# A change to a kernel

A Trainium2 kernel in raw Bass. Each change is traced through the code before it is run; then its result is given, and at the end why.

## The inputs

From the reference program:

~~~python
kernel_name = 'mk_adj_seq_d1_adj_128_027991'
_drawn_inputs = setup_inputs
def setup_inputs(seed: int = 0):
    np.random.seed(seed)
    _w = jnp.asarray
    def _rec_inputs():
        import jax
        import jax.numpy as jnp
        _gk = jax.random.key(seed)
        x = -0.003407 + 1.001 * jax.random.normal(jax.random.fold_in(_gk, 1), (3327, 128), jnp.float32)
        _a = jax.random.bernoulli(jax.random.fold_in(_gk, 2), 0.00120228, (3327, 3327))
        adj = _a.astype(jnp.int32)
        return x, adj
    x, adj = _rec_inputs()
    def _L0_gnn_setup():
        import jax, jax.numpy as jnp
        import numpy as np
        LAYER_IDX = 2
        T = 5
        K = 2
        EXP_DILATION = False
        QUANTILES = (0.25, 0.5, 0.75)
        SELF_RATIO = 0.5
        USE_SELF = True
        RESIDUAL = True
        key = jax.random.key(seed)
        kx, ka, kw = jax.random.split(key, 3)
        N, D = (1024, 128)
        x = jax.random.normal(kx, (N, D), dtype=jnp.float32)
        A = (jax.random.uniform(ka, (N, N)) < 0.05).astype(jnp.int32)
        W = jax.random.normal(kw, (D, D), dtype=jnp.float32) / np.sqrt(D).astype(np.float32)
        b = jnp.zeros((D,), dtype=jnp.float32)
        return {'x': x, 'A': A, 'W': W, 'b': b}
    _L0_gnn_all = _L0_gnn_setup()
    _L0_gnn_in = {k: v for k, v in _L0_gnn_all.items() if k in ('W', 'b', )}
    del _L0_gnn_all
    return {
        "x": x,
        "adj": adj,
        "L0_gnn_W": _L0_gnn_in["W"],
        "L0_gnn_b": _L0_gnn_in["b"],
    }
def setup_inputs(seed=0):
    import zlib
    import numpy as np
    out = dict(_drawn_inputs(seed))
    spreads = {'L0_gnn_b': (0.0, 0.1)}
    factors = {}
    for name, (base, spread) in spreads.items():
        noise = np.random.default_rng([zlib.crc32(name.encode()), seed]).standard_normal(out[name].shape)
        drawn = base * np.exp(spread * noise) if base else spread * noise
        out[name] = jnp.asarray(drawn.astype(out[name].dtype))
    for name, factor in factors.items():
        out[name] = (out[name] * factor).astype(out[name].dtype)
    return out
~~~

## The kernel

This version passes the check below. Parts that the changes do not touch are left out, as marked.

~~~python
from contextlib import ExitStack
import concourse.bass as bass
import numpy as np
from concourse import mybir
F32 = mybir.dt.float32
BF16 = mybir.dt.bfloat16
I32 = mybir.dt.int32
U32 = mybir.dt.uint32
ALU = mybir.AluOpType
ACT = mybir.ActivationFunctionType
AX = mybir.AxisListType
P = 128
D = 128
NT = 26
NP = NT * P
BLOCKS = ((0, 3), (3, 6), (6, 9), (9, 12), (12, 15), (15, 18), (18, 22), (22, 26))
NB = len(BLOCKS)
PAIRS = 3
ALONE = 2 * PAIRS
LAST = NB - 1
HALF = 64
OUT_OF_CLASS = 512
SPACE = 32
RING = 6
IN_FLIGHT = 3
STRIPS = 4
SW = NP // STRIPS
HW = SW // 2
QW = SW // 4
QSTEP = 256
ID_BITS = 10
KEYS = 8
MID = 16
LASTCODE = (1 << (ID_BITS + STRIPS - 1)) + (1 << ID_BITS) - 1
TABLE = LASTCODE + 1 - (1 << ID_BITS)
DUMMY = NP
NDUMMY = NB * P + MID
ROWS = DUMMY + NDUMMY
BIG = float(np.finfo(np.float32).max)
THIRD_HALF = float(np.float32(0.5) * np.float32(1.0 / 3.0))
UNIT = float(1 << ID_BITS)
WIDE = 4
LISTING = (6, 12, 18, 22, 24)
EARLY = BLOCKS[3][1]
def block_of(t):
    return next(b for b, (first, end) in enumerate(BLOCKS) if first <= t < end)
def last_tile(b):
    return BLOCKS[b][1] - 1
def rows_of(b):
    return (BLOCKS[b][1] - BLOCKS[b][0]) * P
def build(nc, N, x_table, xT_in, adj, wT_in, b, flag_rows, out):
    with ExitStack() as ctx:
        def sb(name, shape, dt):
            return ctx.enter_context(nc.sbuf_tensor(name, shape, dt))
        def psum(name, shape, dt=F32):
            return ctx.enter_context(nc.psum_tensor(name, shape, dt))
        def sem(name):
            return ctx.enter_context(nc.semaphore(name))
# ... lines 59 to 71 left out
        before = sb("before", [P, P], BF16)
# ... lines 73 to 101 left out
        removed = sb("removed", [P, 2, 8], F32)
        keys = sb("keys", [P, 2, 8], F32)
        found = sb("found", [P, 2, 8], F32)
        n_found = sb("n_found", [P, 2], F32)
        halves = sb("halves", [P, 2], F32)
        row_sum = sb("row_sum", [P, 2], F32)
# ... lines 108 to 111 left out
        valid = sb("valid", [P, NB], F32)
        idx_a = sb("idx_a", [P, 4], U32)
        idx_b = [sb(f"idx_b{i}", [P, KEYS], U32) for i in range(2)]
        idx_s = [sb(f"idx_s{i}", [P, KEYS], U32) for i in range(2)]
        is_mid = sb("is_mid", [P, NB], BF16)
        hot_mid = sb("hot_mid", [P, NB, MID], F32)
        gath_a = sb("gath_a", [P, 4, D], F32)
        gath_b = [sb(f"gath_b{i}", [P, KEYS, D], F32) for i in range(2)]
        gath_s = [sb(f"gath_s{i}", [P, KEYS, D], F32) for i in range(2)]
# ... lines 121 to 201 left out
        s_step = sem("vector_step")
# ... lines 203 to 216 left out
        s_mrec = sem("mid_rows_collected")
        s_idx_a = sem("indices_a_ready")
        s_idx_b = sem("indices_b_ready")
        s_idx_s = sem("indices_alone_ready")
        s_rows = sem("rows_of_slots_ready")
# ... lines 222 to 224 left out
        s_pads = sem("pads_written")
        s_gath_a = sem("rows_a_gathered")
        s_gath_b = [sem(f"rows_b_gathered{i}") for i in range(2)]
        s_gath_s = [sem(f"rows_alone_gathered{i}") for i in range(2)]
# ... lines 229 to 267 left out
            def load(t):
                if t >= RING:
                    sp.wait_ge(s_sq, t - RING + 1)
                if t >= IN_FLIGHT:
                    u = t - IN_FLIGHT
                    sp.wait_ge(s_adj[u % RING], 16 * (u // RING + 1))
                sp.dma_start(adj_ring[t % RING][:], adj[t * P:(t + 1) * P, :]).then_inc(s_adj[t % RING], 16)
            def write_out(u):
                first, end = BLOCKS[u]
                sp.wait_ge(s_res, u + 1)
                sp.dma_start(out[first * P:end * P, :].rearrange("(t p) d -> p t d", p=P),
                             res[u % 2][:, 0:end - first, :]).then_inc(s_out[u], 16)
# ... lines 280 to 312 left out
                    with sp.If(is_slow > 0):
                        sp.dma_start(a_row[:, 0:N], adj[bass.ds(r, 1), 0:N].broadcast_to([P, N])).then_inc(s_ra, 16)
                        sp.wait_ge(s_ro, 1)
                        sp.sem_clear(s_ro)
                        sp.dma_start(out[bass.ds(r, 1), :].rearrange("a d -> d a"), out_col[:],
                                     allow_slow_non_contiguous=True).then_inc(s_rw, 16)
                        sp.wait_ge(s_rw, 16)
                        sp.sem_clear(s_rw)
            for u in range(LAST):
                sp.wait_ge(s_out[u], 16)
            sp.wait_ge(s_out[LAST], 32)
            sp.wait_ge(s_scat, 16)
        @block.gpsimd
        def _(pool):
            steps = [0]
            def step(ins):
                steps[0] += 1
                ins.then_inc(s_pool_step, 1)
                pool.wait_ge(s_pool_step, steps[0])
            def numbers(ap, pattern, base, by_partition):
                return nc.gpsimd.iota(ap, pattern, base=base, channel_multiplier=by_partition,
                                      allow_small_or_imprecise_dtypes=True)
            step(nc.gpsimd.memset(ones_bf[:], 1.0))
            step(nc.gpsimd.affine_select(out=before[:], in_=ones_bf[:], compare_op=ALU.is_gt, fill=0.0, base=0,
                                         pattern=[[1, P]], channel_multiplier=-1))
            nc.gpsimd.affine_select(out=before[:], in_=before[:], compare_op=ALU.not_equal, fill=float(-OUT_OF_CLASS),
                                    base=0, pattern=[[1, P]], channel_multiplier=-1)
            numbers(slot_code[:], [[1, P]], -OUT_OF_CLASS, 0)
            nc.gpsimd.memset(classes[:, BLOCKS[ALONE][0]:NT, :], 0.0)
            nc.gpsimd.memset(unit_rows[:], 1.0 / UNIT)
            step(nc.gpsimd.memset(word_no[:], 0.0))
            numbers(word_no[0:1, :], [[QSTEP, 4], [0, QW]], 0, 0)
            step(numbers(word_no[SPACE:SPACE + 1, :], [[0, 4], [1, QW]], 0, 0))
            numbers(meta[:, :, 1], [[P, NT]], 0, 0)
            step(numbers(meta[:, :, 2], [[0, NT]], 0, 1))
            nc.gpsimd.sem_inc(s_const, 1)
            step(nc.gpsimd.memset(ident[:], 0.0))
            nc.gpsimd.affine_select(out=ident[:], in_=ident[:], compare_op=ALU.not_equal, fill=1.0, base=0,
                                    pattern=[[-1, P]], channel_multiplier=1)
            nc.gpsimd.memset(ones_f[:], 1.0)
            numbers(slot_no[:], [[1, MID]], 0, 0)
            for s in range(STRIPS):
                nc.gpsimd.memset(bit_mask[:, s:s + 1], (1 << (ID_BITS + s)) + (1 << ID_BITS) - 1)
            numbers(row_nos[:], [[1, WIDE * P]], 1, 0)
            numbers(row_base[:, 0:ALONE + 1], [[3 * P, ALONE + 1]], -1, 0)
            nc.gpsimd.memset(row_base[:, LAST:NB], float(BLOCKS[LAST][0] * P - 1))
            numbers(dummy_row[:], [[P, NB + 1]], DUMMY, 1)
            for s in range(2):
                nc.gpsimd.memset(pads[:, s, :], BIG if s % 2 else -BIG)
            nc.gpsimd.memset(gath_a[:], 0.0)
            for slots, filled in ((gath_b[0], 6), (gath_b[1], 6), (gath_s[0], 4), (gath_s[1], 4)):
                nc.gpsimd.memset(slots[:, 0:filled, :], 0.0)
                for s in range(filled, KEYS):
                    nc.gpsimd.memset(slots[:, s, :], BIG if s % 2 else -BIG)
            nc.gpsimd.memset(ones_i[:], 1)
            numbers(spread[:], [[1, 16], [0, 8]], 0, -1)
            step(numbers(part_i[:], [[0, 1]], 0, 1))
            nc.gpsimd.sem_inc(s_const, 1)
            def gather(slots, indices, k, landed):
                nc.gpsimd.indirect_dma_start(
                    slots[:, k, :], None, x_table, bass.IndirectOffsetOnAxis(ap=indices[:, k:k + 1], axis=0),
                    bounds_check=TABLE - 1, oob_is_err=False).then_inc(landed, 16)
            def gather_pair(j):
                pool.wait_ge(s_idx_a, j + 1)
                for k in range(4):
                    gather(gath_a, idx_a, k, s_gath_a)
                pool.wait_ge(s_idx_b, j + 1)
                if j >= 2:
                    pool.wait_ge(s_pads, j - 1)
                for k in range(KEYS):
                    gather(gath_b[j % 2], idx_b[j % 2], k, s_gath_b[j % 2])
            def gather_alone(i):
                pool.wait_ge(s_idx_s, i + 1)
                for k in range(KEYS):
                    gather(gath_s[i], idx_s[i], k, s_gath_s[i])
            for j in range(PAIRS):
                gather_pair(j)
            gather_alone(0)
            gather_alone(1)
            pool.wait_ge(s_midx, 1)
            pool.wait_ge(s_mpads, 1)
            for u in range(2):
                gather(mgath, midx, u, s_mgath)
            pool.wait_ge(s_sln, 1)
            n_slow = pool.value_load(slow_n[0:1, 0:1], min_val=0, max_val=N)
            pool.wait_ge(s_mrow, 1)
            pool.wait_ge(s_my, 1)
            for b in range(LAST):
                pool.wait_ge(s_out[b], 16)
            nc.gpsimd.indirect_dma_start(
                out, bass.IndirectOffsetOnAxis(ap=mrow[:], axis=0), my[:], None,
                bounds_check=ROWS - 1, oob_is_err=True, compute_op=ALU.add).then_inc(s_scat, 16)
            with pool.If(n_slow > 0):
                pool.wait_ge(s_slsc, 16)
                pool.wait_ge(s_slidx, 1)
                flags = flag_rows.rearrange("(r a) -> r a", a=1)
                for c in range(NB + 1):
                    n = P if c < NB else MID
                    nc.gpsimd.indirect_dma_start(
                        flags, bass.IndirectOffsetOnAxis(ap=flag_idx[0:n, c:c + 1], axis=0), ones_i[0:n, :], None,
                        bounds_check=ROWS - 1, oob_is_err=True).then_inc(s_slbad, 16)
                pool.wait_ge(s_slbad, 16 * (NB + 1))
        @block.scalar
        def _(act):
            def square(t):
                act.wait_ge(s_adj[t % RING], 16 * (t // RING + 1))
                if t >= RING:
                    act.wait_ge(s_w, t - RING + 1)
                with nc.allow_low_precision(reason="sums up to 256 are whole in bf16, larger ones stay large"):
                    nc.scalar.activation(sq_ring[t % RING][:], adj_ring[t % RING][:], ACT.Square,
                                         accum_out=meta[:, t, 0:1]).then_inc(s_sq, 1)
            def write_pads(j):
                act.wait_ge(s_first, j - 1)
                nc.scalar.activation(gath_b[j % 2][:, KEYS - 2:KEYS, :], pads[:], ACT.Copy).then_inc(s_pads, 1)
            def comb_copy(b):
                n = rows_of(b)
                act.wait_ge(s_combps, b + 1)
                if b >= 2:
                    act.wait_ge(s_outps, b - 1)
                nc.scalar.activation(comb[b % 2][:, 0:n], ps_comb[:, 0:n], ACT.Copy).then_inc(s_comb, 1)
            def out_copy(b):
                n = rows_of(b) // P
                act.wait_ge(s_outps, b + 1)
                if b >= 2:
                    act.wait_ge(s_out[b - 2], 16)
                nc.scalar.activation(res[b % 2][:, 0:n, :], ps_out[b % 2][:, 0:n * D].rearrange("p (t d) -> p t d", d=D),
                                     ACT.Copy).then_inc(s_res, 1)
            def find_spots(b):
                at = late_spots[:, b - 4, 0:rows_of(b)]
                act.wait_ge(s_rows, PAIRS if b < ALONE else b - PAIRS + 1)
                nc.scalar.activation(at, row_nos[:, 0:rows_of(b)], ACT.Square, bias=row_use[:, b:b + 1],
                                     scale=-1.0).then_inc(s_near, 1)
                act.wait_ge(s_near, b - 3)
                nc.scalar.activation(at, at, ACT.Relu, bias=ones_f[:, 0:1], scale=-1.0).then_inc(s_spots_late, 1)
            for u in range(2):
                act.wait_ge(s_vconst, 1)
                last = nc.scalar.activation(mgath[:, u, :], mid_pads[:], ACT.Copy)
            last.then_inc(s_mpads, 1)
            for t in range(NT):
                square(t)
                if t == 16:
                    write_pads(2)
                if t == 18:
                    comb_copy(0)
                if t == 21:
                    out_copy(0)
                    comb_copy(1)
            out_copy(1)
            comb_copy(2)
            find_spots(4)
            find_spots(5)
            out_copy(2)
            comb_copy(3)
            find_spots(6)
            out_copy(3)
            find_spots(7)
            comb_copy(4)
            comb_copy(5)
            out_copy(4)
            out_copy(5)
            comb_copy(6)
            out_copy(6)
            act.wait_ge(s_mT, 1)
            for sign in range(2):
                for u in range(2):
                    last = nc.scalar.activation(
                        mval[:, sign, :, u * 8:u * 8 + 8],
                        ps_mT[:, u * P:(u + 1) * P].rearrange("p (m s) -> p m s", s=8), ACT.Copy,
                        scale=-1.0 if sign else 1.0)
            last.then_inc(s_mval, 1)
            act.wait_ge(s_combps, NB)
            nc.scalar.activation(comb[LAST % 2][:, 0:P], ps_comb[:, 0:P], ACT.Copy).then_inc(s_comb, 1)
            act.wait_ge(s_yps, 1)
            nc.scalar.activation(y_sb[:], ps_y, ACT.Copy).then_inc(s_y, 1)
            act.wait_ge(s_myps, 1)
            nc.scalar.activation(my[:], ps_my, ACT.Copy).then_inc(s_my, 1)
            for h in range(2):
                act.wait_ge(s_outps, LAST + 1 + h)
                act.wait_ge(s_out[LAST - 2], 16)
                nc.scalar.activation(res[LAST % 2][:, 2 * h:2 * h + 2, :],
                                     ps_out[1 - h][:, 0:2 * D].rearrange("p (t d) -> p t d", d=D),
                                     ACT.Copy).then_inc(s_res, 1)
        @block.tensor
        def _(pe):
            def count_places(t):
                pe.wait_ge(s_class, t + 1)
                first, end = BLOCKS[block_of(t)]
                last = nc.tensor.matmul(ps_class[:, t, :], before[:], classes[:, t, :], start=(t == first),
                                        stop=True, skip_group_check=True)
                if t + 1 < end:
                    last = nc.tensor.matmul(ps_class[:, t + 1:end, :], ones_bf[:],
                                            classes[:, t:t + 1, :].broadcast_to([P, end - t - 1, 2]), start=False,
                                            stop=False, skip_group_check=True)
                last.then_inc(s_place, 1)
            def number_words(b):
                if b >= 2:
                    pe.wait_ge(s_wread, b - 1)
                for h in range(2):
                    part = slice(h * HW, (h + 1) * HW)
                    nc.tensor.matmul(ps_w[b % 2][h][:, 0:HW], unit_rows[:], word_no[:, part],
                                     start=True, stop=False, skip_group_check=True)
            def fill_words(t):
                b = block_of(t)
                end = t == last_tile(b)
# ... lines 517 to 527 left out
            def count_mid():
                pe.wait_ge(s_ismid, PAIRS + 2)
                for b in range(NB):
                    last = nc.tensor.matmul(ps_mid[:, b:b + 1], before[:], is_mid[:, b:b + 1], start=(b == 0),
                                            stop=True, skip_group_check=True)
                    if b < NB - 1:
                        last = nc.tensor.matmul(ps_mid[:, b + 1:NB], ones_bf[:],
                                                is_mid[:, b:b + 1].broadcast_to([P, NB - 1 - b]), start=False,
                                                stop=False, skip_group_check=True)
                last.then_inc(s_mplace, 1)
            def collect_mid():
                pe.wait_ge(s_mhot, 1)
                for b in range(NB):
                    last = nc.tensor.matmul(ps_mrec, hot_mid[:, b, :], rec[:, b, :], start=(b == 0), stop=(b == NB - 1))
                last.then_inc(s_mrec, 1)
# ... lines 543 to 575 left out
            def listed_part(b):
                first, end = BLOCKS[b]
                pe.wait_ge(s_comb, b + 1)
                for t in range(end - first):
                    last = nc.tensor.matmul(ps_out[b % 2][:, t * D:(t + 1) * D], comb[b % 2][:, t * P:(t + 1) * P],
                                            w_pool[:], start=False, stop=True, skip_group_check=True)
                last.then_inc(s_outps, 1)
            last_first, last_end = BLOCKS[LAST]
            def last_bank(t):
                return ps_out[1 - t // 2][:, t % 2 * D:t % 2 * D + D]
            def own_part_last():
                pe.wait_ge(s_res, LAST)
                for h in range(2):
                    nc.tensor.matmul(ps_out[1 - h][:, 0:2 * D], ones_bf[0:3 * SPACE, :],
                                     b_parts[:, 0:2, :].rearrange("p t d -> p (t d)"), start=True, stop=False,
                                     skip_group_check=True)
                for t in range(WIDE):
                    nc.tensor.matmul(last_bank(t), xT[:, (last_first + t) * P:(last_first + t + 1) * P], w_dense[:],
                                     start=False, stop=False, skip_group_check=True)
            def listed_part_last():
                pe.wait_ge(s_agg_s, 2)
                pe.wait_ge(s_comb, LAST)
                nc.tensor.transpose(ps_comb[:, 0:P], agg[:, LAST, :], ident[:]).then_inc(s_combps, 1)
                pe.wait_ge(s_comb, NB)
                nc.tensor.matmul(ps_y, comb[LAST % 2][:, 0:P], w_pool[:], start=True, stop=True).then_inc(s_yps, 1)
                pe.wait_ge(s_spots_late, 4)
                pe.wait_ge(s_y, 1)
                for t in range(WIDE):
                    nc.tensor.matmul(last_bank(t), late_spots[:, 3, t * P:(t + 1) * P], y_sb[:], start=False,
                                     stop=False, skip_group_check=True)
            def long_part():
                pe.wait_ge(s_mrow, 1)
                pe.wait_ge(s_my, 1)
                for t in range(WIDE):
                    last = nc.tensor.matmul(last_bank(t), mspots[:, t * P:(t + 1) * P], my[:], start=False, stop=True,
                                            skip_group_check=True)
                    if t % 2:
                        last.then_inc(s_outps, 1)
# ... lines 614 to 679 left out
        def _(dve):
            v = nc.vector
            steps = [0]
            def did(ins):
                steps[0] += 1
                ins.then_inc(s_step, 1)
                return steps[0]
            def need(n):
                dve.wait_ge(s_step, n)
            def step(ins):
                need(did(ins))
            def restart():
                dve.sem_clear(s_step)
                steps[0] = 0
# ... lines 694 to 714 left out
            step(v.tensor_scalar(mid_pads[:], pads[:, 1, :], sign_f[:, 0:1], None, ALU.mult))
            dve.sem_inc(s_vconst, 1)
            def class_rows(t):
                dve.wait_ge(s_sq, t + 1)
                b = block_of(t)
                n = meta[:, t, 0:1]
                if b < ALONE:
                    six = b % 2
                    did(v.tensor_scalar(classes[:, t, six:six + 1], n, 6.0, None, ALU.is_equal))
                    step(v.tensor_scalar(classes[:, t, 1 - six:2 - six], n, 7.0, None, ALU.is_ge))
                else:
                    step(v.tensor_scalar(classes[:, t, 0:1], n, 6.0, None, ALU.is_ge))
                dve.sem_inc(s_class, 1)
            def place_rows(t):
                dve.wait_ge(s_place, t + 1)
# ... lines 730 to 735 left out
                                         ps_class[:, t, :].unsqueeze(2).broadcast_to([P, 2, HALF]), ALU.is_equal))
                else:
                    step(v.tensor_tensor(one, slot_code[:], ps_class[:, t, 0:1].broadcast_to([P, P]), ALU.is_equal))
                for s in range(1, STRIPS):
                    last = v.tensor_scalar(hot[t % 3][:, s, :], one, float(1 << s), None, ALU.mult)
                last.then_inc(s_hot, 1)
            def list_words(b):
                dve.wait_ge(s_w, last_tile(b) + 1)
                bank = ps_w[b % 2]
                did(v.tensor_copy(rec[:, b, 0:3], bank[0][:, HW:HW + 3]))
                for q in range(4):
                    last = v.max(rec[:, b, 3 + 8 * q:11 + 8 * q], bank[q // 2][:, q % 2 * QW:q % 2 * QW + QW])
                step(last)
                dve.sem_inc(s_wread, 1)
            def find_keys(blocks):
                k, first = len(blocks), blocks[0]
                end = first + k
                n = rec[:, first:end, 0]
                whole = did(v.tensor_scalar(words_i[:, 0:k, :], rec[:, first:end, 3:35], UNIT, None, ALU.mult))
                g1 = did(v.tensor_scalar(gone[:, 0, 0:k], n, 8.0, 3.0, ALU.is_ge, ALU.add))
                v.tensor_scalar(is_mid[:, first:end], n, 11.0, None, ALU.is_ge).then_inc(s_ismid, 1)
                did(v.tensor_scalar(halves[:, 0:k], n, 8.5, -0.5, ALU.is_ge, ALU.add))
                need(whole)
                coded = did(v.tensor_tensor(
                    codes[:, 0:k, :, :].rearrange("p b w s -> p (b w) s"),
                    words_i[:, 0:k, :].rearrange("p b w -> p (b w)").unsqueeze(2).broadcast_to([P, 32 * k, STRIPS]),
                    bit_mask[:].unsqueeze(1).broadcast_to([P, 32 * k, STRIPS]), ALU.bitwise_and))
                need(g1)
                g2 = did(v.scalar_tensor_tensor(out=gone[:, 1, 0:k], in0=n, scalar=10.0, in1=gone[:, 0, 0:k],
                                                op0=ALU.is_ge, op1=ALU.add))
                rs = did(v.tensor_tensor(row_sum[:, 0:k], rec[:, first:end, 1], rec[:, first:end, 2], ALU.add))
                need(coded)
                for i in range(k):
                    listed = did(v.max(top8[:, i, :], codes[:, i, :, :].rearrange("p w s -> p (w s)")))
                need(g2)
                gn = gone[:, 1, 0:k]
                od = did(v.scalar_tensor_tensor(out=odd[:, 0:k], in0=gn, scalar=-2.0, in1=n, op0=ALU.mult, op1=ALU.add))
                eq = did(v.tensor_tensor(is_gone[:, 0:k, :], slot_no[:, 1:8].unsqueeze(1).broadcast_to([P, k, 7]),
                                         gn.unsqueeze(2).broadcast_to([P, k, 7]), ALU.is_equal))
                need(rs)
                did(v.tensor_tensor(row_off[:, first:end], row_sum[:, 0:k], row_base[:, first:end], ALU.subtract))
                need(max(listed, od))
                did(v.scalar_tensor_tensor(out=removed[:, 0:k, 0], in0=odd[:, 0:k], scalar=0.0, in1=top8[:, 0:k, 0],
                                           op0=ALU.is_equal, op1=ALU.mult))
                need(eq)
                rm = did(v.tensor_tensor(removed[:, 0:k, 1:8], is_gone[:, 0:k, :], top8[:, 0:k, 1:8], ALU.mult))
                did(v.scalar_tensor_tensor(out=target[:, 0:k], in0=n, scalar=-2.0, in1=odd[:, 0:k], op0=ALU.add,
                                           op1=ALU.add))
                need(rm)
                for i in range(k):
                    left = did(v.match_replace(rest[:, i, :], removed[:, i, :],
                                               codes[:, i, :, :].rearrange("p w s -> p (w s)"), 0.0))
                need(left)
                for i in range(k):
                    last = did(v.max(keys[:, i, :], rest[:, i, :]))
                need(last)
            def turned(out_, keys_):
                return v.tensor_scalar(out_, keys_, -1.0, float(LASTCODE), ALU.mult, ALU.add)
            lo, hi = slice(0, HALF), slice(HALF, P)
            def list_pair(j):
                b0, b1 = 2 * j, 2 * j + 1
                both = slice(b0, b1 + 1)
                find_keys((b0, b1))
                did(turned(idx_a[lo, :], keys[lo, 0, 0:4]))
                seen = did(v.tensor_scalar(found[:], keys[:], UNIT, None, ALU.is_ge))
                step(turned(idx_a[hi, :], keys[hi, 1, 0:4]))
                dve.sem_inc(s_idx_a, 1)
                did(turned(idx_b[j % 2][hi, :], keys[hi, 0, :]))
                need(seen)
                counted = did(v.tensor_reduce(n_found[:], found[:], AX.X, ALU.add))
                step(turned(idx_b[j % 2][lo, :], keys[lo, 1, :]))
                dve.sem_inc(s_idx_b, 1)
                did(v.tensor_scalar(bound_b[j % 2][hi, :], halves[hi, 0:1], -BIG, 2.0, ALU.mult, ALU.mult))
                need(counted)
                checked = did(v.tensor_tensor(valid[:, both], n_found[:], target[:], ALU.is_equal))
                did(v.tensor_scalar(bound_b[j % 2][lo, :], halves[lo, 1:2], -BIG, 2.0, ALU.mult, ALU.mult))
                need(checked)
                step(v.tensor_tensor(row_use[:, both], row_off[:, both], valid[:, both], ALU.mult))
                dve.sem_inc(s_rows, 1)
            def list_alone(i):
                b = ALONE + i
                find_keys((b,))
                step(turned(idx_s[i][:], keys[:, 0, :]))
                dve.sem_inc(s_idx_s, 1)
                seen = did(v.tensor_scalar(found[:, 0, :], keys[:, 0, :], UNIT, None, ALU.is_ge))
                h2 = did(v.tensor_scalar(halves[:, 1:2], rec[:, b, 0:1], 6.5, -0.5, ALU.is_le, ALU.add))
                need(seen)
                counted = did(v.tensor_reduce(n_found[:, 0:1], found[:, 0, :], AX.X, ALU.add))
                need(h2)
                did(v.tensor_scalar(bound_s[i][:], halves[:], -BIG, 2.0, ALU.mult, ALU.mult))
                need(counted)
                step(v.tensor_tensor(valid[:, b:b + 1], n_found[:, 0:1], target[:, 0:1], ALU.is_equal))
                step(v.tensor_tensor(row_use[:, b:b + 1], row_off[:, b:b + 1], valid[:, b:b + 1], ALU.mult))
                dve.sem_inc(s_rows, 1)
            def find_spots(b):
                if b >= 2:
                    dve.wait_ge(s_combps, b - 1)
                v.tensor_scalar(spots[b % 2][:, 0:rows_of(b)], row_nos[:, 0:rows_of(b)], row_use[:, b:b + 1], None,
                                ALU.is_equal).then_inc(s_spots, 1)
            def place_mid():
                dve.wait_ge(s_mplace, 1)
                v.tensor_tensor(hot_mid[:], slot_code[:, 0:MID].unsqueeze(1).broadcast_to([P, NB, MID]),
                                ps_mid.unsqueeze(2).broadcast_to([P, NB, MID]), ALU.is_equal).then_inc(s_mhot, 1)
            def low_high(dst_lo, dst_hi, a, c):
                if dst_lo is not None:
                    did(v.tensor_tensor(dst_lo, a, c, ALU.min))
                if dst_hi is not None:
                    did(v.tensor_tensor(dst_hi, a, c, ALU.max))
            def layer_done():
                need(steps[0])
            def pool_a(j):
                dve.wait_ge(s_gath_a, 4 * 16 * (j + 1))
                g = gath_a[:].rearrange("p (a c) d -> p a c d", c=2)
                low_high(a_low[:, 0:2, :], a_low[:, 2:4, :], g[:, :, 0, :], g[:, :, 1, :])
                layer_done()
                did(v.tensor_tensor(a_sum[:, 0, :], a_low[:, 2, :], a_low[:, 3, :], ALU.min))
                step(v.tensor_tensor(a_sum[:, 1, :], a_low[:, 0, :], a_low[:, 1, :], ALU.add))
                did(v.tensor_tensor(agg[lo, 2 * j, :], a_sum[lo, 0, :], a_sum[lo, 1, :], ALU.add))
                step(v.tensor_tensor(agg[hi, 2 * j + 1, :], a_sum[hi, 0, :], a_sum[hi, 1, :], ALU.add))
                dve.sem_inc(s_agg_a, 1)
            def sort_pairs(slots):
                pg = slots[:].rearrange("p (a c) d -> p a c d", c=2)
                pb = quads_b[:].rearrange("p q (h c) d -> p (q h) c d", c=2)
                low_high(pb[:, :, 0, :], pb[:, :, 1, :], pg[:, :, 0, :], pg[:, :, 1, :])
                layer_done()
                qa = quads_a[:].rearrange("p q (h c) d -> p q h (c d)", h=2)
                qb = quads_b[:].rearrange("p q (h c) d -> p q h (c d)", h=2)
                low_high(qa[:, :, 0, :], qa[:, :, 1, :], qb[:, :, 0, :], qb[:, :, 1, :])
            def merge():
                A, B, S = quads_a, quads_b, merged
                layer_done()
                low_high(B[:, :, 1, :], B[:, :, 2, :], A[:, :, 1, :], A[:, :, 2, :])
                layer_done()
                low_high(S[:, 3:11:7, :], S[:, 1:9:7, :], B[:, 0, 1:3, :], B[:, 1, 1:3, :])
                low_high(S[:, 11, :], None, A[:, 0, 3, :], A[:, 1, 3, :])
                low_high(None, S[:, 0, :], A[:, 0, 0, :], A[:, 1, 0, :])
                layer_done()
                low_high(S[:, 4:6, :], S[:, 6:8, :], S[:, 10:12, :], S[:, 0:2, :])
                layer_done()
            def pool_b(j):
                S, T = merged, order
                did(v.tensor_tensor(T[:, 3, :], S[:, 3, :], S[:, 4, :], ALU.max))
                step(v.tensor_tensor(T[:, 0:3, :], S[:, 3:8:2, :], S[:, 4:9:2, :], ALU.min))
                did(v.scalar_tensor_tensor(out=pick[:, 0, :], in0=T[:, 0, :], scalar=bound_b[j % 2][:, 0:1],
                                           in1=T[:, 3, :], op0=ALU.max, op1=ALU.min))
                step(v.tensor_tensor(pick[:, 1, :], T[:, 1, :], T[:, 2, :], ALU.add))
                did(v.tensor_tensor(agg[hi, 2 * j, :], pick[hi, 0, :], pick[hi, 1, :], ALU.add))
                step(v.tensor_tensor(agg[lo, 2 * j + 1, :], pick[lo, 0, :], pick[lo, 1, :], ALU.add))
                dve.sem_inc(s_agg_b, 1)
            def sort_b(j):
                dve.wait_ge(s_gath_b[j % 2], KEYS * 16 * (j // 2 + 1))
                sort_pairs(gath_b[j % 2])
                dve.sem_inc(s_first, 1)
            def pool_alone(i):
                dve.wait_ge(s_gath_s[i], KEYS * 16)
                sort_pairs(gath_s[i])
                merge()
                S, T = merged, order
                did(v.tensor_tensor(T[:, 3:5, :], S[:, 3:6:2, :], S[:, 4:7:2, :], ALU.max))
                step(v.tensor_tensor(T[:, 0:3, :], S[:, 3:8:2, :], S[:, 4:9:2, :], ALU.min))
                did(v.scalar_tensor_tensor(out=pick[:, 0, :], in0=T[:, 0, :], scalar=bound_s[i][:, 0:1],
                                           in1=T[:, 3, :], op0=ALU.max, op1=ALU.min))
                step(v.scalar_tensor_tensor(out=pick[:, 1, :], in0=T[:, 4, :], scalar=bound_s[i][:, 1:2],
                                            in1=T[:, 2, :], op0=ALU.max, op1=ALU.min))
                step(v.tensor_tensor(pick[:, 2, :], pick[:, 0, :], pick[:, 1, :], ALU.add))
                v.tensor_tensor(agg[:, ALONE + i, :], pick[:, 2, :], T[:, 1, :], ALU.add).then_inc(s_agg_s, 1)
            class_rows(0)
            for t in range(NT):
                place_rows(t)
                if t + 1 < NT and t not in LISTING:
                    class_rows(t + 1)
                if t in (3, 9, 15):
                    list_words((t - 3) // 3)
                if t in (6, 12, 18):
                    j = (t - 6) // 6
                    list_words(2 * j + 1)
                    list_pair(j)
                if t == 7:
                    find_spots(0)
                    find_spots(1)
                if t in (17, 21):
                    find_spots((t - 9) // 4)
                if t == 10:
                    pool_a(0)
                if t == 13:
                    sort_b(0)
                if t == 14:
                    merge()
                    pool_b(0)
                if t == 16:
                    pool_a(1)
                if t == 19:
                    sort_b(1)
                if t == 20:
                    merge()
                    pool_b(1)
                if t == 22:
                    list_words(6)
                    list_alone(0)
                if t == 21:
                    pool_a(2)
                if t == 23:
                    sort_b(2)
                if t == 24:
                    merge()
                if t == 25:
                    pool_b(2)
                if t in LISTING:
                    class_rows(t + 1)
            list_words(7)
            list_alone(1)
            place_mid()
            counts = rec[:, :, 0]
            first_alone = BLOCKS[ALONE][0]
            ps_pairs, ps_alone = ps_class[:, 0:first_alone, :], ps_class[:, first_alone:NT, :]
            bad_rows = bad[:, NB:].rearrange("p (t c) -> p t c", c=2)
            ng = did(v.tensor_scalar(negative[:], ps_place[:, 0:2 * NT], 0.0, None, ALU.is_lt))
            signs = negative[:].rearrange("p (t c) -> p t c", c=2)
            did(v.scalar_tensor_tensor(out=bad_t[:, 0, :], in0=counts, scalar=6.0, in1=valid[:], op0=ALU.is_ge,
                                       op1=ALU.subtract))
            did(v.tensor_scalar(bad_t[:, 1, :], ps_mid, float(MID - OUT_OF_CLASS), None, ALU.is_lt))
            need(ng)
            did(v.scalar_tensor_tensor(out=bad_rows[:, 0:first_alone, :], in0=ps_pairs,
                                       scalar=float(HALF - OUT_OF_CLASS), in1=signs[:, 0:first_alone, :],
                                       op0=ALU.is_ge, op1=ALU.mult))
            did(v.scalar_tensor_tensor(out=bad_rows[:, first_alone:NT, :], in0=ps_alone,
                                       scalar=float(P - OUT_OF_CLASS), in1=signs[:, first_alone:NT, :],
                                       op0=ALU.is_ge, op1=ALU.mult))
            layer_done()
            did(v.tensor_tensor(bad[:, 0:NB], bad_t[:, 0, :], bad_t[:, 1, :], ALU.subtract))
            did(v.tensor_tensor(over_i[:], bad_rows[:, :, 0], bad_rows[:, :, 1], ALU.add))
            layer_done()
            v.tensor_reduce(slow_sum[:], bad[:], AX.X, ALU.add).then_inc(s_slsum, 1)
            S, T = merged, order
            gath = gath_s[0]
            pg = gath[:].rearrange("p (a c) d -> p a c d", c=2)
            pb = quads_b[:].rearrange("p q (h c) d -> p (q h) c d", c=2)
            qa = quads_a[:].rearrange("p q (h c) d -> p q h (c d)", h=2)
            qb = quads_b[:].rearrange("p q (h c) d -> p q h (c d)", h=2)
            n = mrec[:, 0:1]
            flat = mcodes[:].rearrange("p w s -> p (w s)")
            dve.wait_ge(s_mrec, 1)
            copied = did(v.tensor_copy(mrec[:], ps_mrec))
            dve.wait_ge(s_gath_s[0], KEYS * 16)
            did(v.tensor_tensor(pb[:, :, 0, :], pg[:, :, 0, :], pg[:, :, 1, :], ALU.min))
            need(copied)
            whole = did(v.tensor_scalar(mwords[:], mrec[:, 3:35], UNIT, None, ALU.mult))
            g1 = did(v.tensor_scalar(mgone[:, 0:1], n, 12.0, 5.0, ALU.is_ge, ALU.add))
            did(v.tensor_scalar(mless2[:], n, -2.0, None, ALU.add))
            pairs = did(v.tensor_tensor(pb[:, :, 1, :], pg[:, :, 0, :], pg[:, :, 1, :], ALU.max))
            need(whole)
            coded = did(v.tensor_tensor(mcodes[:], mwords[:].unsqueeze(2).broadcast_to([MID, 32, STRIPS]),
                                        bit_mask[0:MID, :].unsqueeze(1).broadcast_to([MID, 32, STRIPS]),
                                        ALU.bitwise_and))
            need(g1)
            g2 = did(v.scalar_tensor_tensor(out=mgone[:, 1:2], in0=n, scalar=14.0, in1=mgone[:, 0:1], op0=ALU.is_ge,
                                            op1=ALU.add))
            need(pairs)
            did(v.tensor_tensor(qa[:, :, 0, :], qb[:, :, 0, :], qb[:, :, 1, :], ALU.min))
            need(coded)
            first8 = did(v.max(mlist[:, 0:8], flat))
            need(g2)
            did(v.scalar_tensor_tensor(out=mgone[:, 2:3], in0=mgone[:, 1:2], scalar=-2.0, in1=n, op0=ALU.mult,
                                       op1=ALU.add))
            quads = did(v.tensor_tensor(qa[:, :, 1, :], qb[:, :, 0, :], qb[:, :, 1, :], ALU.max))
            need(first8)
            left = did(v.match_replace(mrest[:], mlist[:, 0:8], flat, 0.0))
            need(quads)
            A, B = quads_a, quads_b
            did(v.tensor_tensor(B[:, :, 1, :], A[:, :, 1, :], A[:, :, 2, :], ALU.min))
            need(left)
# ... lines 1007 to 1027 left out
            cut = did(v.tensor_scalar(mkeys[:], mtop[:], 0.0, float(LASTCODE), ALU.max, ALU.min))
            did(v.tensor_scalar(mfound[:], mtop[:], UNIT, None, ALU.is_ge))
            both = did(v.tensor_tensor(S[:, 6:8, :], S[:, 10:12, :], S[:, 0:2, :], ALU.max))
            need(cut)
            step(v.tensor_scalar(mkeys[:], mkeys[:], -1.0, float(LASTCODE), ALU.mult, ALU.add))
            dve.sem_inc(s_mkeys, 1)
            counted = did(v.tensor_reduce(mcount[:], mfound[:], AX.X, ALU.add))
            need(both)
            did(v.tensor_tensor(T[:, 3:5, :], S[:, 3:6:2, :], S[:, 4:7:2, :], ALU.max))
            need(counted)
            checked = did(v.scalar_tensor_tensor(out=mvalid[:, 0:1], in0=mcount[:], scalar=mgone[:, 2:3],
                                                 in1=mless2[:], op0=ALU.subtract, op1=ALU.is_equal))
# ... lines 1040 to 1043 left out
            scaled = did(v.tensor_scalar(mvalid[:, 1:2], mvalid[:, 0:1], THIRD_HALF, None, ALU.mult))
            did(v.scalar_tensor_tensor(out=mbad[:], in0=n, scalar=11.0, in1=mvalid[:, 0:1], op0=ALU.is_ge,
                                       op1=ALU.subtract))
            need(row)
# ... lines 1048 to 1057 left out
            step(v.tensor_scalar(mdiag[:, 1, :], ident[0:MID, 0:MID], mvalid[:, 1:2], None, ALU.mult))
            dve.sem_inc(s_mdiag, 1)
            picked = did(v.scalar_tensor_tensor(out=pick[:, 1, :], in0=T[:, 4, :], scalar=bound_s[0][:, 1:2],
                                                in1=T[:, 2, :], op0=ALU.max, op1=ALU.min))
# ... lines 1062 to 1071 left out
            need(chosen)
            chosen = did(v.tensor_reduce(midx_f[:], msel[:], AX.X, ALU.add))
            need(chosen)
            v.tensor_copy(midx[:], midx_f[:]).then_inc(s_midx, 1)
            need(inside)
            step(v.tensor_scalar(mspots[:], row_nos[0:MID, :], mlast[:, 2:3], None, ALU.is_equal))
            dve.sem_inc(s_mrow, 1)
            dve.wait_ge(s_mwide, 1)
            v.tensor_copy(slow_n[:], ps_slow).then_inc(s_sln, 1)
            step(v.tensor_copy(mscale[:], ps_mn[:, MID:2 * MID]))
            for q, (edge, op) in enumerate(((13.0, ALU.is_ge), (13.0, ALU.is_lt), (15.0, ALU.is_lt), (15.0, ALU.is_ge))):
                did(v.scalar_tensor_tensor(out=mwt[:, q, :], in0=ps_mn[:, 0:MID], scalar=edge,
                                           in1=mscale[:], op0=op, op1=ALU.mult))
# ... lines 1085 to 1098 left out
            layer_done()
            v.tensor_reduce(maggT[:], mpart[:], AX.X, ALU.add).then_inc(s_magg, 1)
            dve.wait_ge(s_sln, 1)
            n_slow = dve.value_load(slow_n[0:1, 0:1], min_val=0, max_val=N)
            with dve.If(n_slow > 0):
# ... lines 1104 to 1114 left out
                with dve.Fori(0, N) as r:
                    is_slow = dve.value_load(slow_row[0:1, bass.ds(r, 1)], min_val=0, max_val=1)
                    with dve.If(is_slow > 0):
# ... lines 1118 to 1136 left out
                        step(v.tensor_scalar(nb, nb, sc[:, 3:4], None, ALU.mult))
                        step(v.tensor_reduce(sc[:, 4:5], nb, AX.X, ALU.add))
                        step(v.tensor_tensor(vals[:, 0:N], xt, nb, ALU.mult))
                        step(v.tensor_scalar(nb, nb, -1.0, BIG, ALU.add, ALU.mult))
# ... lines 1141 to 1152 left out
                        for q, (mul, add, shift) in enumerate(((1.0, 3.0, 2), (1.0, 1.0, 1), (3.0, 3.0, 2))):
# ... lines 1154 to 1158 left out
                            step(v.scalar_tensor_tensor(out=nbr, in0=rank, scalar=sc[:, 7:8], in1=ranked,
                                                        op0=ALU.is_equal, op1=ALU.mult))
                            step(v.tensor_reduce(sc[:, 8 + q:9 + q], nbr, AX.X, ALU.add))
                        step(v.tensor_scalar(sc[:, 12:13], sc[:, 8:9], THIRD_HALF, None, ALU.mult))
                        step(v.scalar_tensor_tensor(out=sc[:, 13:14], in0=sc[:, 9:10], scalar=THIRD_HALF,
# ... lines 1164 to 1172 left out
def lay_out(x, adj, W):
    N = x.shape[0]
# ... lines 1175 to 1187 left out
def kernel(**inputs):
# ... lines 1189 to 1192 left out
    N = x.shape[0]
# ... lines 1194 to 1196 left out
    args = [nc.dram_tensor(name, a.shape, mybir.dt.from_np(a.dtype), kind="ExternalInput").ap()
            for name, a in arrays.items()]
    args.append(nc.dram_tensor("flag_rows", (ROWS,), I32, kind="Internal").ap())
    args.append(nc.dram_tensor("out_0", (ROWS, D), F32, kind="ExternalOutput").ap())
# ... lines 1201 to 1204 left out
~~~

## The check

Each version is built for the chip and then run in the instruction-level simulator with its race detector on. The run must end, and the outputs must be finite and agree with the reference within bounds. A version can fail by a data race, a semaphore race, a deadlock, NaN or inf, wrong values, a read of memory that it has not written, or a refusal by the build. The simulator fills memory that was never written with NaN and refuses most reads of bytes that still belong to an earlier tile.

## Change 1, to the kernel above

~~~diff
--- before.py
+++ after.py
@@ -373,14 +373,14 @@
                     slots[:, k, :], None, x_table, bass.IndirectOffsetOnAxis(ap=indices[:, k:k + 1], axis=0),
                     bounds_check=TABLE - 1, oob_is_err=False).then_inc(landed, 16)
             def gather_pair(j):
-                pool.wait_ge(s_idx_a, j + 1)
-                for k in range(4):
-                    gather(gath_a, idx_a, k, s_gath_a)
                 pool.wait_ge(s_idx_b, j + 1)
                 if j >= 2:
                     pool.wait_ge(s_pads, j - 1)
                 for k in range(KEYS):
                     gather(gath_b[j % 2], idx_b[j % 2], k, s_gath_b[j % 2])
+                pool.wait_ge(s_idx_a, j + 1)
+                for k in range(4):
+                    gather(gath_a, idx_a, k, s_gath_a)
             def gather_alone(i):
                 pool.wait_ge(s_idx_s, i + 1)
                 for k in range(KEYS):
@@ -450,7 +450,7 @@
             last.then_inc(s_mpads, 1)
             for t in range(NT):
                 square(t)
-                if t == 16:
+                if t == 13:
                     write_pads(2)
                 if t == 18:
                     comb_copy(0)
@@ -796,15 +796,15 @@
                 b0, b1 = 2 * j, 2 * j + 1
                 both = slice(b0, b1 + 1)
                 find_keys((b0, b1))
+                did(turned(idx_b[j % 2][hi, :], keys[hi, 0, :]))
+                seen = did(v.tensor_scalar(found[:], keys[:], UNIT, None, ALU.is_ge))
+                step(turned(idx_b[j % 2][lo, :], keys[lo, 1, :]))
+                dve.sem_inc(s_idx_b, 1)
                 did(turned(idx_a[lo, :], keys[lo, 0, 0:4]))
-                seen = did(v.tensor_scalar(found[:], keys[:], UNIT, None, ALU.is_ge))
+                need(seen)
+                counted = did(v.tensor_reduce(n_found[:], found[:], AX.X, ALU.add))
                 step(turned(idx_a[hi, :], keys[hi, 1, 0:4]))
                 dve.sem_inc(s_idx_a, 1)
-                did(turned(idx_b[j % 2][hi, :], keys[hi, 0, :]))
-                need(seen)
-                counted = did(v.tensor_reduce(n_found[:], found[:], AX.X, ALU.add))
-                step(turned(idx_b[j % 2][lo, :], keys[lo, 1, :]))
-                dve.sem_inc(s_idx_b, 1)
                 did(v.tensor_scalar(bound_b[j % 2][hi, :], halves[hi, 0:1], -BIG, 2.0, ALU.mult, ALU.mult))
                 need(counted)
                 checked = did(v.tensor_tensor(valid[:, both], n_found[:], target[:], ALU.is_equal))
@@ -906,6 +906,8 @@
                     class_rows(t + 1)
                 if t in (3, 9, 15):
                     list_words((t - 3) // 3)
+                if t in (12, 18):
+                    pool_a((t - 12) // 6)
                 if t in (6, 12, 18):
                     j = (t - 6) // 6
                     list_words(2 * j + 1)
@@ -915,31 +917,21 @@
                     find_spots(1)
                 if t in (17, 21):
                     find_spots((t - 9) // 4)
-                if t == 10:
-                    pool_a(0)
-                if t == 13:
-                    sort_b(0)
-                if t == 14:
+                if t in (10, 16):
+                    sort_b((t - 10) // 6)
+                if t in (11, 17):
                     merge()
-                    pool_b(0)
-                if t == 16:
-                    pool_a(1)
-                if t == 19:
-                    sort_b(1)
-                if t == 20:
-                    merge()
-                    pool_b(1)
+                    pool_b((t - 11) // 6)
                 if t == 22:
                     list_words(6)
                     list_alone(0)
-                if t == 21:
-                    pool_a(2)
                 if t == 23:
                     sort_b(2)
                 if t == 24:
                     merge()
                 if t == 25:
                     pool_b(2)
+                    pool_a(2)
                 if t in LISTING:
                     class_rows(t + 1)
             list_words(7)
~~~

### Trace

1. The diff, hunk by hunk.
   - `gather_pair`: the 8 gathers into `gath_b[j % 2]` (waits on `s_idx_b`, `s_pads`) now precede the 4 into `gath_a` (wait on `s_idx_a`).
   - Scalar loop: `write_pads(2)` moves from after `square(16)` to after `square(13)`; it touches `gath_b[0][:, 6:8, :]`, `s_first`, `s_pads`.
   - `list_pair`: `idx_b` is written and signalled before `idx_a`; `found` and `n_found` keep their producers but change neighbours.
   - Vector loop: `pool_a(0)`, `pool_a(1)` go to t = 12, 18, before `list_pair`; `pool_a(2)` goes to t = 25 after `pool_b(2)`.
   - Vector loop: `sort_b(0)`, `sort_b(1)` go to t = 10, 16; `merge()` and `pool_b` go to t = 11, 17. Pair 2 keeps 23, 24, 25.

2. Are the indices complete when they are signalled? `find_keys` ends in `need(last)`, so `keys` is finished. `did(turned(idx_b[j % 2][hi, :], ...))`, `seen`, then `step(turned(idx_b[j % 2][lo, :], ...))`: `step` waits for the full count, so all three have completed before `dve.sem_inc(s_idx_b, 1)`. For `idx_a`, the lo half is a `did`, `counted` another, the hi half a `step`; its wait covers the lo half before `dve.sem_inc(s_idx_a, 1)`. Both halves are in place at each signal.

3. Are the statistics in `list_pair` still ordered? `n_found` reads `found`; `need(seen)` stands before it, and the `step` on `idx_b` lo had already covered `seen`. `valid` reads `n_found` after `need(counted)`. `halves`, `target` and `row_off` come from `find_keys` and are covered by the first full `step`. `bound_b` halves are waited for by the final `step` on `row_use`, before `s_rows`. No read lost its wait.

4. Can `gath_a`, a single buffer, be overwritten while it is still read? Pair 0: `s_idx_a` reaches 1 at t = 6, the four gathers add 64 to `s_gath_a`. `pool_a(0)` at t = 12 waits for 64, reads, and passes `layer_done()`. Only then does `list_pair(1)`, later in the same iteration, raise `s_idx_a` to 2, which gates the next four gathers. Pair 1: wait for 128 at t = 18, then `list_pair(2)` raises it to 3. Pair 2: wait for 192 at t = 25, with nothing following. The textual place of `if t in (12, 18): pool_a(...)` above `if t in (6, 12, 18):` is what decides this. It also means that pairs never share counts in flight on `s_gath_a`, the hazard the Trainium skill's DMA page describes for two DMAs on one semaphore.

5. Can `idx_a` be rewritten while a gather reads it? `list_pair(1)` writes `idx_a` after `pool_a(0)` saw 64, the full completion of the four gathers that read it. The same holds at t = 18 with 128. For `idx_b[0]`, rewritten at t = 18, `sort_b(0)` at t = 10 saw `s_gath_b[0]` at 128. `idx_b[1]` is written once, at t = 12.

6. Does moving `write_pads(2)` race with readers or gathers? It waits `s_first >= 1`. `sort_b(0)` waits for 128 on `s_gath_b[0]`, and `sort_pairs` reads `gath_b[0]` only in the first `low_high`, then `layer_done()`, and `dve.sem_inc(s_first, 1)` comes after that. So all reads and all first gathers of `gath_b[0]` are finished before the copy. The second gathers wait `s_idx_b >= 3` and `s_pads >= 1`, so they land after the pads. Covered both ways.

7. Could the earlier `write_pads(2)` block the scalar engine for ever? After `square(13)`, `s_sq` is 14. The needed `s_first` comes at vector t = 10. There the vector engine needs `class_rows(11)`, so `s_sq >= 12`, and `place_rows(10)`. `sort_b(0)` needs gathers whose indices came at t = 6. `load(t)` with `s_sq` = 14 may go up to t = 19, far beyond tile 11. Before, the pause was after square 16 for vector t = 13: the same lag of three tiles. The order of work on the tensor engine is partly left out, but the printed chain needs nothing later than tile 11 or so.

8. Does the pool queue close a cycle? Order now: pair 0 (`s_idx_b` 1, `s_idx_a` 1, both t = 6), pair 1 (both t = 12), pair 2 (both t = 18, `s_pads` 1), then alone 0 (t = 22). Consumers: `sort_b(0)` t = 10, `pool_a(0)` t = 12, `sort_b(1)` t = 16, `pool_a(1)` t = 18, `sort_b(2)` t = 23, `pool_a(2)` t = 25. At t = 12, `pool_a(0)` stands before `list_pair(1)` and needs only pair 0's gathers, whose indices are six trips old. No cycle.

9. Are the sorting scratch buffers free at the new times? `sort_b(0)` fills `quads_b`, `quads_a` at t = 10; its last layer is not waited for there, but `merge()` at t = 11 begins with `layer_done()`. `pool_b(0)` ends in `step`, so `merged`, `order` and `pick` are free before t = 16, and pair 1 is finished at t = 17 before t = 23. `pool_a` never falls between a sort and its `pool_b`: 12, 18, and after `pool_b(2)` at 25. The declarations are left out, but even shared scratch with `a_low` would not be in use together. `bound_b[0]` is read at t = 11 and rewritten at t = 18; `bound_b[1]` is written at t = 12, read at t = 17.

10. Does the consumer of `agg` see a complete block? `s_agg_a` and `s_agg_b` each still count one per pair, after the last write of that part. Both halves of pair 0 are ready at t = 12 instead of 14, pair 1 at 18 instead of 20, pair 2 at 25 as before. `find_spots(2)` at t = 17 needs `s_combps >= 1`, hence pair 0 only; `find_spots(3)` at t = 21 needs 2, which is again pair 0. The waits in `turn` are left out. A read of a whole [P, D] block needs both parts, and each part has its own semaphore; if one wait covered only part b, part a would now be the later one. That cannot be settled from printed lines.

11. Are the values unchanged? Each gather keeps its slot, index column and bounds; the pads still go in before pair 2's gathers; `agg` receives the same sums in the same operand order. No new operand shape or engine appears, and no space is added.

12. Weighing: every buffer reuse has its wait. The riskiest access is the second round of gathers into `gath_a`, closed by `pool_a` standing before `list_pair` in the same trip, with `pool.wait_ge(s_idx_a, j + 1)`. The remaining doubt is the unseen tensor-engine schedule. The forecast is a pass.

Verdict before the run: it passes the check (chance of passing: 91 in 100).

### Result

The version passed the check.

## Why change 1 passed

A near version failed with a data race:

~~~text
RaceCondition: Single-core race (core 0)
WRITE(idx_a) without proper synchronization with prior op READ(idx_a) that updates rows_a_gathered to 16, but this WRITE only waited on rows_a_gathered >= 0.
Prior Instruction I-309 :  PL DMACopy out=[dt.float32@gath_a_set:[[512, 128], [1, 128]]] in=[dt.float32@in_table_set:[[128, 8192], [1, 128]], dt.uint32@idx_a_set:[[4, 128], [1, 1]], R[Pool_val_8191_307]] queue=qPoolDynamic mode=Copy oob_is_err=False cce_op=AluOpType.bypass single_packet=False ant_dge_precooked=False  update:S[rows_a_gathered]+=16
[cut]
~~~

From that version to this one:

~~~diff
--- before.py
+++ after.py
@@ -907,4 +907,6 @@
                 if t in (3, 9, 15):
                     list_words((t - 3) // 3)
+                if t in (12, 18):
+                    pool_a((t - 12) // 6)
                 if t in (6, 12, 18):
                     j = (t - 6) // 6
@@ -921,6 +923,4 @@
                     merge()
                     pool_b((t - 11) // 6)
-                if t in (14, 20):
-                    pool_a((t - 14) // 6)
                 if t == 22:
                     list_words(6)
~~~

The place where it could most easily have broken is the single buffer `idx_a`. `list_pair(1)` rewrites it at t = 12 and `list_pair(2)` at t = 18, while the pool queue's DMAs of the previous pair read it as their offsets. Only `dve.wait_ge(s_gath_a, 4 * 16 * (j + 1))` inside `pool_a` tells the vector engine that those reads are over. The change keeps it right with `if t in (12, 18):` / `pool_a((t - 12) // 6)`, placed above `if t in (6, 12, 18):`. The wait for 64 (then 128) therefore precedes the rewrite in the same iteration.

The near version ran `pool_a` at t = 14 and 20, after `list_pair` at 12 and 18. Its message names that pair: WRITE(idx_a) against the READ(idx_a) of I-309 (out `gath_a`), with the write having "only waited on rows_a_gathered >= 0". The wait in `sort_b` could not help: it is on `s_gath_b`, and the gathers that raise it are issued before the four that read `idx_a`.

The rule comes from the message and the code: a write must be ordered after the completion of the earlier reader, here by a wait on the semaphore that this reader updates. The DMA page of the Trainium skill supports it, since only the full completion count says that a DMA has finished. In the passing kernel before the change, `pool_a(0)` at t = 10 and `pool_a(1)` at t = 16 gave the same protection. What the near version would do on a chip was not run.

The trace in hindsight. The forecast was right. Step 5 decided it: `idx_a` is rewritten only after `pool_a` saw 64, then 128. Step 4 closes the same order for `gath_a`, and step 12 puts that buffer first as the riskiest, while the near version's message names `idx_a`. The counts recompute: 4 × 16 = 64 and 128 for `s_gath_a`, 8 × 16 = 128 for `s_gath_b[0]`, loads up to t = 19 with `s_sq` = 14, and `s_pads` 1 for pair 2. 

Steps 7 and 10 rested partly on left-out lines (the tensor engine's order and the waits in `turn`). The result settles both doubts for the simulator: no deadlock appeared, and no read of a half-written `agg` was reported.

To carry over. When the consumer of a DMA is moved later, list every buffer that its wait also releases, the index buffer of an indirect DMA as well as the landing buffer, and check that the wait still comes before the next rewrite of each.
